# A change to a kernel

A Trainium2 kernel in raw Bass. Each change is traced through the code before it is run; then its result is given, and at the end why.

## The inputs

The reference program's inputs, by name, type and shape:

~~~text
x: float32 [6250, 128]
src: int32 [100000]
dst: int32 [100000]
edge_attr_16: float32 [100000, 16]
L0_gnn_Wk: float32 [128, 128]
L0_gnn_bk: float32 [128]
L0_gnn_Wq: float32 [128, 128]
L0_gnn_bq: float32 [128]
L0_gnn_Wv: float32 [128, 128]
L0_gnn_bv: float32 [128]
L0_gnn_Wa: float32 [128, 128]
L0_gnn_ba: float32 [128]
L0_gnn_rel_att: float32 [8, 16, 16]
L0_gnn_rel_msg: float32 [8, 16, 16]
L0_gnn_rel_pri: float32 [8]
L0_gnn_skip: float32 [1]
L1_gnn_We: float32 [16, 128]
L1_gnn_be: float32 [128]
L1_gnn_W1: float32 [4, 128, 128]
L1_gnn_b1: float32 [4, 128]
L1_gnn_W2: float32 [4, 128, 128]
L1_gnn_b2: float32 [4, 128]
L1_gnn_gamma: float32 [4, 128]
L1_gnn_beta: float32 [4, 128]
L2_gnn_W1: float32 [128, 128]
L2_gnn_b1: float32 [128]
L2_gnn_W2: float32 [128, 128]
L2_gnn_b2: float32 [128]
L3_gnn_W: float32 [128, 128]
L3_gnn_W_self: float32 [128, 128]
~~~

## The kernel

This version passes the check below. Parts that the changes do not touch are left out, as marked.

~~~python
from contextlib import ExitStack, contextmanager
import itertools
import numpy as np
import concourse.bass as bass
from concourse import mybir
def build_program(nc, t, out):
    f32, i32 = mybir.dt.float32, mybir.dt.int32
    ALU, ACT, AX = mybir.AluOpType, mybir.ActivationFunctionType, mybir.AxisListType
    ds = bass.ds
    P = 128
    N, D = t["x"].shape
    E, ED = t["edge_attr_16"].shape
    LAYERS = t["L1_gnn_W1"].shape[0]
    HEADS, DK = t["L0_gnn_rel_att"].shape[:2]
    J = 4
    CHUNK = J * P
    CHUNKS = -(-E // CHUNK)
    EP = CHUNKS * CHUNK
    WINDOWS = -(-N // P)
    NP = WINDOWS * P
    PAD_DST = NP - 1
    assert PAD_DST >= N
    STEPS = CHUNKS + WINDOWS - 1
    LAST = STEPS
# ... lines 25 to 31 stand in the diff
    COLS = D + HEADS + 1
    EPS = 1e-5
    FLOOR = -1.5e38
    CHUNK_, SLOT_, WIN_, GROUP_, END_ = (0, 255), (8, 7), (11, 63), (17, 7), (20, 1)
# ... lines 36 to 42 stand in the diff
    assert HALVES[-1][1] == GROUP
    N_ONEHOT = LAST + 2
    N_STEP = LAST + 1
    N_AGG = LAST + 1
    ctx = ExitStack()
    with ctx:
        def sb(name, shape, dt=f32):
            return ctx.enter_context(nc.sbuf_tensor(name, shape, dt))
        def pb(name, shape, dt=f32):
            return ctx.enter_context(nc.psum_tensor(name, shape, dt))
        def sem(name):
            return ctx.enter_context(nc.semaphore(name))
        def dram(name, shape, dt=f32):
            return nc.dram_tensor(name, shape, dt).ap()
# ... lines 57 to 61 left out
        tab_d = dram("node_rows", (2, NP, D))
        v_d = dram("value_rows_by_edge", (CHUNKS, P, J * D))
        score_d = dram("scores_by_edge", (EP * HEADS,))
        weight_d = dram("weights_by_edge", (EP * HEADS,))
# ... lines 66 to 71 stand in the diff
        kv_words = RING * J * 2 * D
        sums = sb("sums", [P, max(WINDOWS * AGGW, kv_words)])
# ... lines 74 to 84 stand in the diff
        dst_rows = rows[:, 0:RING * CHUNK].rearrange("p (s e) -> p s e", s=RING)
        vals = rows[:, :].rearrange("p (s j k) -> p s j k", s=RING, j=J)
        q_flat = q_res[:, :, :].rearrange("p w d -> p (w d)")
        gates = slots_of(q_flat)
        assert D == P
        SUM_, SLOTS_, COUNT_, ENDS_, ENDED_ = range(5)
        TURNS_ = LAST // UNROLL
        SUM_WORDS, ROW_WORDS = 8, 12
        away = sb("away", [P, (LAST + 4) * J])
        early = sb("early", [P, TURNS_ * (SUM_WORDS + ROW_WORDS)])
        sum_words = early[0:1, 0:TURNS_ * SUM_WORDS].bitcast(i32).rearrange("a (i n) -> a i n", n=SUM_WORDS)
        row_words = early[0:1, TURNS_ * SUM_WORDS:TURNS_ * (SUM_WORDS + ROW_WORDS)].bitcast(i32)\
            .rearrange("a (i n) -> a i n", n=ROW_WORDS)
        assert 4 * CHUNKS <= TURNS_ * (SUM_WORDS + ROW_WORDS)
        onehots = sb("onehots", [P, 4, J, P])
# ... lines 100 to 103 left out
        GROUP_WORDS = GROUP * D
        nodes = sb("nodes", [P, 3 * GROUP_WORDS])
        group_u = nodes[:, 0:GROUP_WORDS].rearrange("p (w d) -> p w d", d=D)
        group_t = nodes[:, GROUP_WORDS:2 * GROUP_WORDS]
        group_h = nodes[:, 2 * GROUP_WORDS:3 * GROUP_WORDS]
# ... lines 109 to 114 stand in the diff
        b_qkv = nodes[:, GROUP_WORDS + 2 * D:GROUP_WORDS + 5 * D].rearrange("p (a d) -> p a d", d=D)
        dst_flat = nodes[:, 2 * GROUP_WORDS:2 * GROUP_WORDS + FLAT]
        away_rows = nodes[:, 0:2 * CHUNK].rearrange("p (g e) -> p g e", g=2)
        assert 2 * CHUNK <= 2 * GROUP_WORDS
        prod = msg[:, 0, :, 0:D]
        part = sb("part", [P, 2, FH])
# ... lines 121 to 123 left out
        idx_all = sb("idx_all", [P, CHUNKS * J], i32)
# ... lines 125 to 155 left out
        cf = sb("cf", [P, 3, 2])
        wf = sb("wf", [P, 3, 2])
        div = sb("div", [P, WINDOWS])
        div_i = sb("div_i", [P, WINDOWS], i32)
        table_f = sb("table_f", [P, 3, 2])
        pos_f = sb("pos_f", [P, 3, 2])
# ... lines 162 to 167 stand in the diff
        mv = sb("mv", [P, WINDOWS, 2])
        rstd = sb("rstd", [P, WINDOWS])
# ... lines 170 to 201 left out
        ps_seg = [pb("ps_seg0", [P, 512]), pb("ps_seg1", [P, 512])]
        ps_big = [pb("ps_big0", [P, 512]), pb("ps_big1", [P, 512])]
        seg_four = ps_seg + ps_big
# ... lines 205 to 207 left out
        nothing = ps_seg[0][:, 0:1]
# ... lines 209 to 215 left out
        table_made = sem("table_made")
        table_stored = sem("table_stored")
# ... lines 218 to 220 left out
        words_loaded = sem("words_loaded")
# ... lines 222 to 258 left out
        edges_moved = sem("edges_moved")
        batches_moved = sem("batches_moved")
# ... lines 261 to 268 stand in the diff
        slot_free = sem("slot_free")
        rows_ready = sem("rows_ready")
        onehot_ready = sem("onehot_ready")
# ... lines 272 to 277 left out
        segsum_ready = sem("segsum_ready")
        agg_added = sem("agg_added")
# ... lines 280 to 282 left out
        agg_cleared = sem("agg_cleared")
# ... lines 284 to 289 left out
        node_turned = sem("node_turned")
# ... lines 291 to 293 left out
        node_mm2_ready = sem("node_mm2_ready")
        node_finished = sem("node_finished")
        group_done = sem("group_done")
        group_stored = sem("group_stored")
# ... lines 298 to 313 left out
        L1_PASS = 2
        CONV_PASS = L1_PASS + LAYERS
        LIN_PASS = CONV_PASS + 2
        GATE_TURNS = CHUNKS // UNROLL
        assert CHUNKS % UNROLL == 0 and UNROLL % 2 == 0 and GATE_TURNS < LAST // UNROLL
# ... lines 319 to 326 stand in the diff
        def one_before(value, count):
            return nc.s_assert_within(value - 1, 0, count - 2, skip_runtime_bounds_check_because="it is inside an If of value != 0")
        class Chain:
            def __init__(self, eng, semaphore, base=0):
                self.eng, self.sem, self.base, self.n = eng, semaphore, base, 0
            def __call__(self, ins, alone=False):
                ins.then_inc(self.sem, 1)
                self.n += 1
                if alone:
                    wait_alone(self.eng, "dve", self.sem, self.base + self.n)
                else:
                    self.eng.wait_ge(self.sem, self.base + self.n)
        load_no = itertools.count()
        class StepRow:
            def __init__(self, rows, at):
                self.rows, self.at = rows, at
            def get(self, field, most, step=0):
                shift, mask = field
                value = (self.rows[self.at + step] >> shift) & mask
                return nc.s_assert_within(value, 0, most, skip_runtime_bounds_check_because="the table holds no more")
            def ends(self, step):
                return (self.rows[self.at + step] >> END_[0]) != 0
        def each_step(eng, name, body, after=None, buffers=2, behind=None, turns=(0, LAST // UNROLL)):
            def load_rows(first):
                regs = [eng.alloc_register(f"{name}_row{i}_{next(load_no)}") for i in range(ROWS)]
                eng.load(regs, steps[0:1, ds(first, ROWS)])
                return [eng.snap(r, donate=True) for r in regs], regs
            def make_turn(i):
                rows_, regs = load_rows(i * UNROLL)
                for n in range(UNROLL):
                    body(i * UNROLL + (n + 1), (n + 1) % buffers, i * (UNROLL // 2) + (n + 1) // 2, StepRow(rows_, n + 1 + BEFORE))
                    if behind is not None and n + 1 in behind:
                        turn_ = StepRow(rows_, UNROLL + BEFORE)
                        with eng.If(turn_.ends(-1 - UNROLL)):
                            behind[n + 1](turn_.get(GROUP_, GROUPS - 1, -1 - UNROLL))
                if after is not None:
                    after(i * UNROLL + UNROLL, StepRow(rows_, UNROLL + BEFORE))
                for r in regs:
                    eng.free_register(r)
            begin, end = turns
            if begin == 0:
                rows_, regs = load_rows(0)
# ... lines 369 to 371 left out
            if end - begin == 1:
                make_turn(begin)
            else:
                with engine_loop(eng, begin, end) as i:
# ... lines 376 to 394 stand in the diff
            for r, value in zip(regs, words):
                eng.reg_alu(r, value, least, ALU.max)
            yield [up_to(eng.snap(r, donate=True), most) for r in regs]
            for r in regs:
                eng.free_register(r)
        def up_to(value, most):
            return nc.s_assert_within(value, 0, most, skip_runtime_bounds_check_because="the table holds no more")
# ... lines 402 to 424 left out
        def is_first(s):
            return isinstance(s, int) and s == 0
# ... lines 427 to 461 left out
        def _(sp):
# ... lines 463 to 503 left out
            sp.wait_ge(table_made, 1)
            sp.dma_start(steps_d.rearrange("(g p) -> p g", p=P), tabi[:, :]).then_inc(table_stored, 16)
            sp.wait_ge(table_stored, 16)
# ... lines 507 to 512 stand in the diff
                wait_alone(sp, "sp", qkv_kept, w + 1)
                sp.dma_start(kv_d[ds(w * P, P), :], kv_out[:, u, :]).then_inc(kv_stored[u], 16)
# ... lines 515 to 524 left out
            TURNS = CHUNKS // RING
# ... lines 526 to 528 left out
            def load_free(first, count):
                regs = [sp.alloc_register(f"free_at{i}_{next(load_no)}") for i in range(count)]
                sp.load(regs, free_at[0:1, ds(first, count)])
                return [sp.snap(r, donate=True) & 255 for r in regs], regs
            def chunk_pass(k, kind, read_sem, read_base, also=None):
                gathers = kind != "values"
                before = 0 if kind == "scores" else (k - 1) * TURNS
                gates_before = (k - L1_PASS) * TURNS
                def load_idx(turn, half):
                    sp.dma_start(idx_all[:, ds(turn * (RING * J), RING * J)].rearrange("p (c j) -> p c j", j=J),
                                 idx_by_turn[ds(turn, 1)].rearrange("g p c j -> p (g c) j")).then_inc(idx_loaded[half], 16)
                def fill(c, r):
                    if kind == "scores":
                        sp.dma_start(dst_rows[:, r, :], dst_by_chunk[ds(c, 1), 0, :].broadcast_to([P, CHUNK]))\
# ... lines 543 to 552 stand in the diff
                def spill(c, r, turn):
                    wait_alone(sp, "sp", rows_landed[r], (turn + 1) * (16 * J))
# ... lines 555 to 562 left out
                if kind in ("edges", "rows"):
                    wait_alone(sp, "sp", group_stored, (k - 1) * (16 * GROUPS))
                    wait_alone(sp, "sp", segsum_ready, N_STEP * sum_no(k))
                wait_alone(sp, "sp", read_sem, read_base)
                if kind == "scores":
                    load_idx(1, 1)
                for r in range(RING):
                    if gathers:
                        sp.sem_inc(slot_free, 1)
# ... lines 572 to 578 left out
                def make_turn(turn, half, more=True):
                    early = 0 if isinstance(turn, int) and turn == 1 else 1
                    freed, regs = load_free(turn * RING - (RING + early), RING + early)
                    for r in range(RING):
                        if kind == "scores":
                            wait_alone(sp, "sp", read_sem, freed[early + r])
                            sp.wait_ge(spilled[r], turn * 16).then_inc(slot_free, 1)
                        elif gathers:
                            sp.wait_ge(read_sem, freed[early + r] + read_base).then_inc(slot_free, 1)
                        else:
                            wait_alone(sp, "sp", read_sem, freed[early + r] + read_base)
                        fill(turn * RING + r, r)
                        if kind == "values" and r == 0 and more:
                            load_weights(turn + 1, 1 - half)
                        if kind == "scores":
                            follow(turn, r)
                            if r == 1 and early:
                                wait_alone(sp, "sp", score_added, freed[0])
                                store_scores(turn - 2)
                    if kind == "scores" and more:
                        load_idx(turn + 1, 1 - half)
                    for reg in regs:
                        sp.free_register(reg)
# ... lines 602 to 611 left out
            def load_words():
                sp.wait_ge(words_stored, 16)
                by_turn = lambda field, first, count: words_d[field:field + 1, first:first + LAST]\
# ... lines 615 to 633 left out
            sp.wait_ge(score_added, N_STEP)
# ... lines 635 to 642 left out
            sp.dma_start(away[:, :].rearrange("p (s j) -> p s j", j=J),
                         away_d[BEFORE:BEFORE + LAST + 4, :].rearrange("s (p j) -> p s j", j=J)).then_inc(away_loaded, 16)
# ... lines 645 to 647 left out
            def load_weights(turn, half):
                sp.dma_start(score[:, ds(turn * RING, RING), :], by_chunk(weight_d)[:, ds(turn * RING, RING), :])\
                    .then_inc(weights_loaded[half], 16)
# ... lines 651 to 658 left out
                    sp.dma_start(b2_row[:, n, :], one(t[name]).broadcast_to([P, D])).then_inc(layer_weights, 16)
            with sp.Fori(0, LAYERS) as l:
# ... lines 661 to 669 stand in the diff
            nc.gpsimd.memset(int_flat[:, :], PAD_DST)
            nc.gpsimd.memset(zeros[:, :], 0.0)
# ... lines 672 to 691 left out
            nc.gpsimd.affine_select(out=ident[:, :], in_=ident[:, :], compare_op=ALU.not_equal, fill=1.0,
                                    base=0, pattern=[[-1, P]], channel_multiplier=1).then_inc(consts_made, 1)
            with if_unsorted(pool, "pool"):
                pool.sem_inc(batches_moved, 1)
                with pool.Fori(0, FLAT) as i:
# ... lines 697 to 703 left out
                    pool.indirect_dma_start(attr_sorted_d, place, sort_attr, None).then_inc(edges_moved, 16)
                    wait_alone(pool, "pool", sources_moved, (i + 1) * 16)
                    wait_alone(pool, "pool", edges_moved, (i + 1) * 32)
                    pool.sem_inc(batches_moved, 1)
            def gather_pass(k, table, part_=0, gated=False):
# ... lines 709 to 718 stand in the diff
                    turn = pair * 2 + half
                    if first and r == 0:
                        pool.wait_ge(idx_loaded[half], (pair + 1) * 16)
                    wait_alone(pool, "pool", slot_free, before * RING + c + 1)
                    for j in range(J):
                        pool.indirect_dma_start(
                            target[:, r, j, :], None, table,
                            bass.IndirectOffsetOnAxis(ap=idx_all[:, c * J + j:c * J + j + 1], axis=0),
                            element_offset=part_ * (NP * D)).then_inc(rows_landed[r], 16)
                        if first:
                            if j == 0 and not (isinstance(c, int) and c < 2):
                                tell_rows((r - 2) % RING, turn if r >= 2 else turn - 1)
                        elif j == J - 2 and not is_first(c):
                            tell_rows((r - 1) % RING, turn if r >= 1 else turn - 1)
                for c in range(CHUNKS):
                    body(c, c % (2 * RING), c // (2 * RING))
                for r in range(RING - 2 if first else RING - 1, RING):
                    tell_rows(r, CHUNKS // RING - 1)
# ... lines 737 to 744 left out
            for g in range(2):
                pool.indirect_dma_start(away_rows[:, g, :], None, dst_d.rearrange("(c e) -> c e", e=CHUNK),
                                        bass.IndirectOffsetOnAxis(ap=chunk_of[:, g:g + 1], axis=0)).then_inc(away_fetched, 16)
            wait_alone(pool, "pool", weights_loaded[0], 16)
            nc.gpsimd.memset(vals[:, :, :, D + HEADS:COLS], 1.0).then_inc(ones_set, 1)
            def weigh(c, n, pair):
# ... lines 751 to 757 stand in the diff
                    out=vals[:, r, :, 0:D].rearrange("p j (h d) -> p j h d", d=DK),
                    in0=vals[:, r, :, 0:D].rearrange("p j (h d) -> p j h d", d=DK),
                    in1=score[:, ds(c, 1), :].rearrange("p c (j h a) -> p (c j) h a", h=HEADS, a=1)
                        .to_broadcast([P, J, HEADS, DK]),
                    op=ALU.mult).then_inc(weighted, 1)
# ... lines 763 to 773 stand in the diff
            pe.wait_ge(consts_made, 3)
            pe.wait_ge(order_counted, 1)
# ... lines 776 to 872 left out
            def chunk_words(flat_, slot, first, count):
                return flat_[:, ds(slot + first, count)]
# ... lines 875 to 899 left out
            with pe.Fori(0, LAYERS) as l:
# ... lines 901 to 934 left out
                def first_step(i, words):
                    with clamped(pe, words[5:6], 1, CHUNKS) as counts:
                        pe.wait_ge(rows_ready, row_base + counts[0])
# ... lines 938 to 940 left out
                def layer_steps(i, words, more):
                    told = [pe.compute_val(i * UNROLL + add_base + (n + 1)) for n in range(1, UNROLL + 1)]
                    marked = [pe.compute_val(i * UNROLL + mark_base + n) for n in range(1, UNROLL + 1)]
                    steps_to = UNROLL if more else UNROLL - 1
                    with clamped(pe, words[6:6 + steps_to], 1, CHUNKS) as counts:
                        landed = [pe.compute_val(row_base + c) for c in counts]
                    for n in range(1, UNROLL + 1):
                        u = n % 2
                        if more or n < UNROLL:
                            pe.wait_ge(rows_ready, landed[n - 1])
                            add_gates(up_to(words[n], (RING - 1) * SLOT), 1 - u, marked[n - 1])
                        else:
                            wait_alone(pe, "pe", onehot_ready, marked[n - 1])
                        sum_messages(u, told[n - 1])
                        part = {1: layer_turn, 2: layer_hidden, 3: layer_sum}.get(n)
# ... lines 956 to 958 left out
                for begin, end, more in ((0, TURNS_ - 1, True), (TURNS_ - 1, TURNS_, False)):
                    each_turn(pe, "pe", row_words, slice(0, 12), lambda i, words: layer_steps(i, words, more), (begin, end))
                for part in (layer_turn, layer_hidden, layer_sum):
                    part(GROUPS - 1)
            for i_conv in range(3):
# ... lines 964 to 969 stand in the diff
                        wait_alone(pe, "pe", node_t_ready, g * 4 + (n_conv * GROUPS * 2 + h + 2))
                        for i in range(a, b):
                            last = nc.tensor.transpose(ps_t[h][:, (i - a) * P:(i - a + 1) * P], self_u[:, i, :], ident[:, :])
                        last.then_inc(node_turned, 1)
                def conv_sum(g):
                    if i_conv < 2:
                        sum_products(n_conv, g, lambda i: [(of_window(group_t, i), w_conv[:, i_conv, :])],
                                     lambda h: wait_alone(pe, "pe", node_t_ready, g * 2 + (n_conv * GROUPS * 2 + h + 2)))
                    else:
# ... lines 979 to 1010 stand in the diff
            act.wait_ge(consts_made, 2)
            for dst, src in loads_once()[FIRST_LOADS:]:
# ... lines 1013 to 1040 left out
            act.sem_inc(gate_ready, 1)
# ... lines 1042 to 1175 left out
        def _(dve):
# ... lines 1177 to 1256 left out
            def divide(x, by, quotient, remainder):
                assert all((n * (65536 // by + 1)) >> 16 == n // by for n in range(256))
                whole_i, whole = div_i[0:x.shape[0], 0:x.shape[1]], div[0:x.shape[0], 0:x.shape[1]]
                chain(V.tensor_scalar(whole_i, x, float(65536 // by + 1), None, ALU.mult))
                chain(V.tensor_single_scalar(whole_i, whole_i, 16, ALU.arith_shift_right))
                chain(V.tensor_copy(whole, whole_i))
                if quotient is not None:
                    chain(V.tensor_copy(quotient, whole))
                chain(V.scalar_tensor_tensor(remainder, whole, -float(by), x, ALU.mult, ALU.add))
            slot_f, group_f, end_f = (table_f[:, n, :] for n in range(3))
# ... lines 1267 to 1276 left out
            V.tensor_copy(word[:, ENDED_, :], group_f).then_inc(words_made, 1)
            dve.wait_ge(words_made, 1)
            chain(V.scalar_tensor_tensor(end_f, end_f, float(1 << END_[0] - GROUP_[0]), group_f, ALU.mult, ALU.add))
            chain(V.scalar_tensor_tensor(end_f, end_f, float(1 << GROUP_[0] - WIN_[0]), wf[:, 0, :], ALU.mult, ALU.add))
# ... lines 1281 to 1286 stand in the diff
            spread = lambda a: a.rearrange("p (h a) -> p h a", a=1).to_broadcast([P, HEADS, DK])
            chain(V.tensor_tensor(by_head(w_qkv[:, 0, :]), by_head(w_qkv[:, 0, :]), spread(pri[:, :]), ALU.mult))
            chain(V.tensor_tensor(by_head(b_qkv[:, 0, :]), by_head(b_qkv[:, 0, :]), spread(pri[:, :]), ALU.mult))
# ... lines 1290 to 1319 left out
            def add_scores(count, u, c):
# ... lines 1321 to 1323 left out
                mine = score[:, ds(c, 1), :].rearrange("p c k -> p (c k)")
                V.tensor_tensor(mine, mine, part[:, u, :], ALU.add).then_inc(score_added, 1)
            def score_step(s, u, turn, row):
# ... lines 1327 to 1329 left out
                c, slot = row.get(CHUNK_, CHUNKS - 1), row.get(SLOT_, RING - 1)
# ... lines 1331 to 1399 left out
                chain(V.scalar_tensor_tensor(b_e[:, :, h], from_right, carry[:, 1, h:h + 1], b_e[:, :, h], ALU.add, ALU.max))
                V.tensor_tensor(a_e[:, :, h], score_e[:, :, h], b_e[:, :, h], ALU.subtract).then_inc(shifted, 1)
# ... lines 1402 to 1409 stand in the diff
            def sum_pass(k, start, finish, depth, halves=2):
                n_ = sum_no(k)
                base = dve.snap(n_ * N_STEP)
                wait_alone(dve, "dve", agg_cleared, n_ * GROUPS)
                dve.sem_inc(agg_added, 1)
                dve.wait_ge(segsum_ready, base)
                for n in range(depth):
                    mark_step(n * J, n)
                def end_group(g):
                    wait_alone(dve, "dve", node_mm2_ready, (n_ * GROUPS + g) * 2 + 2)
                    finish(g)
                def steps_of(i, words):
                    upto = [dve.compute_val(i * UNROLL + base + n) for n in range(UNROLL + 2)]
                    for n in range(1, UNROLL + 1):
                        mine = sums[:, ds(up_to(words[n - 1], (WINDOWS - 1) * AGGW), D)]
                        at = i * (UNROLL * J) + (n - 1 + depth) * J
                        dve.wait_ge(agg_added, upto[n])
                        dve.lower_ap(mine)
                        dve.lower_ap(away[:, ds(at, J)])
                        dve.wait_ge(segsum_ready, upto[n])
                        V.tensor_tensor(mine, mine, seg_four[(n - 1) % depth][:, 0:D], ALU.add).then_inc(agg_added, 1)
                        mark_step(at, (n - 1) % depth)
                    with dve.If(words[4] != 0), clamped(dve, words[5:6], 0, GROUPS - 1) as group:
                        end_group(group[0])
                    with dve.If(words[6] != 0), clamped(dve, words[7:8], 0, GROUPS - 1) as group:
                        g = group[0]
                        wait_alone(dve, "dve", node_turned, (n_ * GROUPS + g) * 2 + (g * (halves - 2) + 1))
# ... lines 1437 to 1442 stand in the diff
                return a[:, ds(g * GROUP + first, end - first), :]
            def summed(h, banks=ps_t):
                first, end = HALVES[h]
# ... lines 1446 to 1567 left out
            for i in range(3):
# ... lines 1569 to 1575 left out
                def finish_conv(g):
                    do = Chain(dve, group_chain[2 + i], g * OPS_CONV[i])
                    if i == 2:
                        V.tensor_tensor(of_half(x_res, g, 0), of_half(x_res, g, 0), summed(0), ALU.add)
                        V.tensor_tensor(of_half(x_res, g, 1), of_half(x_res, g, 1), summed(1), ALU.add).then_inc(node_finished, 1)
                        wait_alone(dve, "dve", node_finished, sum_no(k) * GROUPS + g + 2)
                        dve.sem_inc(group_done, 1)
                    else:
# ... lines 1584 to 1588 left out
                        dve.sem_inc(node_finished, 1)
                        do(V.tensor_tensor(grp(h_res, g), grp(h_res, g), down(b_conv[:, i, :]), ALU.add), alone=True)
                        if i == 0:
                            V.scalar_tensor_tensor(grp(h_res, g), grp(h_res, g), 0.0, across(dinv[:, ds(g * GROUP, GROUP)]),
                                                   ALU.max, ALU.mult).then_inc(group_done, 1)
                        else:
                            do(V.scalar_tensor_tensor(grp(x_res, g), grp(h_res, g), 0.0, grp(x_res, g), ALU.max, ALU.add),
                               alone=True)
# ... lines 1597 to 1603 stand in the diff
        'L2_gnn_b1', 'L2_gnn_W2', 'L2_gnn_b2', 'L3_gnn_W', 'L3_gnn_W_self']
def kernel(**inputs):
# ... lines 1606 to 1618 left out
~~~

## The check

Each version is built for the chip and then run in the instruction-level simulator with its race detector on. The run must end, and the outputs must be finite and agree with the reference within bounds. A version can fail by a data race, a semaphore race, a deadlock, NaN or inf, wrong values, a read of memory that it has not written, or a refusal by the build. The simulator fills memory that was never written with NaN and refuses most reads of bytes that still belong to an earlier tile.

## Change 1, to the kernel above

~~~diff
--- before.py
+++ after.py
@@ -25,7 +25,8 @@
     assert STEPS % 2 == 0 and CHUNKS % 4 == 0 and WINDOWS % 2 == 1
     RING = 7
     GROUP = 7
-    assert CHUNKS % RING == 0 and WINDOWS % GROUP == 0
+    WIDE = 2 * RING
+    assert CHUNKS % RING == 0 and CHUNKS % WIDE == 0 and WINDOWS % GROUP == 0
     FLAT = EP // P
     FH = J * HEADS
     AGGW = D + HEADS + 1
@@ -36,7 +37,7 @@
     UNROLL = 4
     BEFORE = 1
     ROWS = 2 * UNROLL
-    assert LAST % UNROLL == 0 and GROUP >= UNROLL
+    assert LAST % UNROLL == 0 and GROUP >= UNROLL and LAST // UNROLL % 2 == 1
     assert CHUNKS <= 255 and RING <= 7 and WINDOWS < 63 and WINDOWS // GROUP < 8
     assert LAST + ROWS <= 2 * P
     HALVES = ((0, 4), (4, 7))
@@ -66,6 +67,7 @@
         attr_sorted_d = dram("edge_attr_sorted", (EP, ED))
         gate_d = dram("gates_by_edge", (CHUNKS, P, J * D))
         words_d = dram("step_words_by_field", (5, 2 * P), i32)
+        wide_d = dram("wide_slots_by_step", (2 * P,), i32)
         away_d = dram("distances_by_step", (2 * P, CHUNK))
         x_res = sb("x_res", [P, WINDOWS, D])
         h_res = sb("h_res", [P, WINDOWS, D])
@@ -74,11 +76,16 @@
         agg = sums[:, 0:WINDOWS * AGGW].rearrange("p (w k) -> p w k", k=AGGW)
         kv_rows = sums[:, 0:kv_words].rearrange("p (s j d) -> p s j d", s=RING, j=J)
         score = sb("score", [P, CHUNKS, FH])
-        q_res = sb("q_res", [P, WINDOWS + 1, D])
+        SLOT = J * COLS
+        Q_WORDS = (WINDOWS + 1) * D
+        stock = sb("stock", [P, Q_WORDS + RING * SLOT])
+        q_res = stock[:, 0:Q_WORDS].rearrange("p (w d) -> p w d", d=D)
         scan_a = q_res[:, :, :].rearrange("p w d -> p (w d)")[:, 0:FLAT * HEADS]
         scan_b = sums[:, 0:FLAT * HEADS]
-        rows = sb("rows", [P, RING * J * COLS])
-        SLOT = J * COLS
+        rows = stock[:, Q_WORDS:Q_WORDS + RING * SLOT]
+        wide_rows = stock[:, Q_WORDS - (WIDE - RING) * SLOT:Q_WORDS + RING * SLOT]
+        wide_ring = wide_rows.rearrange("p (s k) -> p s k", s=WIDE)[:, :, 0:CHUNK].rearrange("p s (j d) -> p s j d", j=J)
+        assert (WIDE - RING) * SLOT <= Q_WORDS
         slots_of = lambda flat: flat[:, 0:RING * SLOT].rearrange("p (s k) -> p s k", s=RING)[:, :, 0:CHUNK]\
             .rearrange("p s (j d) -> p s j d", j=J)
         ring = slots_of(rows[:, :])
@@ -109,6 +116,14 @@
         score_words = score[:, :, :].rearrange("p c k -> p (c k)")
         self_u = score_words[:, 0:GROUP_WORDS].rearrange("p (w d) -> p w d", d=D)
         self_t = score_words[:, GROUP_WORDS:2 * GROUP_WORDS]
+        marks_odd = score_words[:, 2 * GROUP_WORDS:2 * GROUP_WORDS + J * CHUNK].rearrange("p (u j n) -> p u j n", u=4, j=J)
+        ROW_TURN, SUM_TURN = 12, 8
+        words_at = 2 * GROUP_WORDS + J * CHUNK
+        row_turns = score_words[0:1, words_at:words_at + TURNS_ * ROW_TURN].bitcast(i32)\
+            .rearrange("a (i n) -> a i n", n=ROW_TURN)
+        sum_turns = score_words[0:1, words_at + TURNS_ * ROW_TURN:words_at + TURNS_ * (ROW_TURN + SUM_TURN)].bitcast(i32)\
+            .rearrange("a (i n) -> a i n", n=SUM_TURN)
+        assert words_at + TURNS_ * (ROW_TURN + SUM_TURN) <= CHUNKS * FH
         node_u = nodes[:, 0:2 * D].rearrange("p (u d) -> p u d", d=D)
         node_t = nodes[:, GROUP_WORDS:GROUP_WORDS + 2 * D].rearrange("p (u d) -> p u d", d=D)
         w_qkv = nodes[:, 2 * D:5 * D].rearrange("p (a d) -> p a d", d=D)
@@ -162,6 +177,7 @@
         tabi = sb("tabi", [P, 2], i32)
         word = sb("word", [P, 5, 2], i32)
         chunk_of = sb("chunk_of", [P, 2], i32)
+        wide_of = sb("wide_of", [P, 2], i32)
         base_of = sb("base_of", [P, 2])
         steps = sb("steps", [1, 2 * P], i32)
         ones_row = sb("ones_row", [P, P])
@@ -261,8 +277,8 @@
         sort_reloaded = sem("sort_reloaded")
         idx_loaded = [sem("idx_loaded0"), sem("idx_loaded1")]
         rows_landed = [sem(f"rows_landed{r}") for r in range(RING)]
-        gates_landed = [sem(f"gates_landed{r}") for r in range(RING)]
-        values_landed = [sem(f"values_landed{r}") for r in range(RING)]
+        wide_landed = [sem(f"wide_landed{r}") for r in range(WIDE - RING)] + rows_landed
+        slot_loaded = [sem(f"slot_loaded{r}") for r in range(RING)]
         spilled = [sem(f"spilled{r}") for r in range(RING)]
         dst_row_landed = [sem(f"dst_row_landed{r}") for r in range(RING)]
         dst_row_ready = sem("dst_row_ready")
@@ -319,8 +335,10 @@
         sum_no = lambda k: k - 1
         WORD_LOADS = 11
         N_ODD = LAST + 3
-        onehot_no = lambda k, s: k * N_ONEHOT + s + (1 if isinstance(k, int) and k == 0 else N_ODD - N_ONEHOT + 1)\
-            + (2 * (k - CONV_PASS) if isinstance(k, int) and k > CONV_PASS else 0)
+        onehot_no = lambda k, s: k * N_ONEHOT + s + (1 if isinstance(k, int) and k == 0 else N_ODD - N_ONEHOT + 1)
+        conv_mark = lambda k, s: onehot_no(CONV_PASS, 0) + (k - CONV_PASS) * LAST + s
+        TURN_LOADS = 11
+        turn_no = lambda k: N_STEP * (CONV_PASS - 1) + (k - CONV_PASS) * TURNS_
         GROUPS = WINDOWS // GROUP
         def wait_alone(eng, name, semaphore, value):
             eng.wait_ge(semaphore, value).then_inc(waits_alone[name], 1)
@@ -376,19 +394,19 @@
                     make_turn(i)
         def engine_loop(eng, first, end):
             return eng.Fori(first, end)
+        def one_turn(eng, name, table, columns, i, body):
+            regs = [eng.alloc_register(f"{name}_word{n}_{next(load_no)}") for n in range(columns.stop - columns.start)]
+            eng.load(regs, table[0:1, ds(i, 1), columns].rearrange("a i n -> a (i n)"))
+            body(i, [eng.snap(r, donate=True) for r in regs])
+            for r in regs:
+                eng.free_register(r)
         def each_turn(eng, name, table, columns, body, turns=(0, LAST // UNROLL)):
-            def make_turn(i):
-                regs = [eng.alloc_register(f"{name}_word{n}_{next(load_no)}") for n in range(columns.stop - columns.start)]
-                eng.load(regs, table[0:1, ds(i, 1), columns].rearrange("a i n -> a (i n)"))
-                body(i, [eng.snap(r, donate=True) for r in regs])
-                for r in regs:
-                    eng.free_register(r)
             begin, end = turns
             if end - begin == 1:
-                make_turn(begin)
+                one_turn(eng, name, table, columns, begin, body)
             else:
                 with engine_loop(eng, begin, end) as i:
-                    make_turn(i)
+                    one_turn(eng, name, table, columns, i, body)
         @contextmanager
         def clamped(eng, words, least, most):
             regs = [eng.alloc_register(f"clamped{n}_{next(load_no)}") for n in range(len(words))]
@@ -507,6 +525,8 @@
             sp.dma_start(steps[0:1, :], steps_d.rearrange("(a s) -> a s", a=1)).then_inc(steps_loaded, 16)
             sp.wait_ge(words_made, 1)
             sp.dma_start(words_d.rearrange("f (g p) -> p f g", p=P), word[:, :, :]).then_inc(words_stored, 16)
+            sp.wait_ge(table_made, 2)
+            sp.dma_start(wide_d.rearrange("(g p) -> p g", p=P), wide_of[:, :]).then_inc(table_stored, 16)
             sp.dma_start(tab_d[1].rearrange("(p w) d -> p (w d)", p=P),
                          score[:, :, :].rearrange("p c k -> p (c k)")[:, 0:WINDOWS * D]).then_inc(table_cleared, 16)
             def store_kv(w, u, turn):
@@ -543,10 +563,10 @@
                             .then_inc(dst_row_landed[r], 16)
                     if kind == "edges":
                         sp.dma_start(gates[:, r, :, :], gate_d[ds(c, 1)].rearrange("c p (j d) -> p (c j) d", d=D))\
-                            .then_inc(gates_landed[r], 16)
+                            .then_inc(slot_loaded[r], 16)
                     if kind == "values":
                         sp.dma_start(vals[:, r, :, 0:D], v_d[ds(c, 1)].rearrange("c p (j d) -> p (c j) d", d=D))\
-                            .then_inc(values_landed[r], 16)
+                            .then_inc(slot_loaded[r], 16)
                 def tell_dst_row(r, turn):
                     wait_alone(sp, "sp", dst_row_landed[r], (turn + 1) * 16)
                     sp.sem_inc(dst_row_ready, 1)
@@ -661,9 +681,40 @@
                 k = l + L1_PASS
                 chunk_pass(k, "edges", gates_added, l * N_STEP, also=lambda: layer_loads(l))
             sp.wait_ge(gates_added, LAYERS * N_STEP)
+            sp.wait_ge(table_stored, 32)
+            by_turn = lambda field, first, turns, count: words_d[field:field + 1, first:first + turns * UNROLL]\
+                .rearrange("a (i n) -> a i n", n=UNROLL)[:, :, 0:count]
+            for to, source in (
+                (row_turns[0:1, :, 0:4], wide_d[BEFORE:BEFORE + LAST].rearrange("(a i n) -> a i n", a=1, n=UNROLL)),
+                (row_turns[0:1, :, 4:8], by_turn(COUNT_, BEFORE, TURNS_, 4)),
+                (row_turns[0:1, :, 8:9], by_turn(ENDS_, 0, TURNS_, 1)),
+                (row_turns[0:1, :, 9:10], by_turn(ENDED_, 0, TURNS_, 1)),
+                (row_turns[0:1, 1:TURNS_, 10:11], by_turn(ENDS_, 0, TURNS_ - 1, 1)),
+                (row_turns[0:1, 1:TURNS_, 11:12], by_turn(ENDED_, 0, TURNS_ - 1, 1)),
+                (sum_turns[0:1, :, 0:4], by_turn(SUM_, BEFORE, TURNS_, 4)),
+                (sum_turns[0:1, 1:TURNS_, 4:5], by_turn(ENDS_, 0, TURNS_ - 1, 1)),
+                (sum_turns[0:1, 1:TURNS_, 5:6], by_turn(ENDED_, 0, TURNS_ - 1, 1)),
+                (sum_turns[0:1, :, 6:7], by_turn(ENDS_, UNROLL, TURNS_, 1)),
+                (sum_turns[0:1, :, 7:8], by_turn(ENDED_, UNROLL, TURNS_, 1)),
+            ):
+                sp.dma_start(to, source).then_inc(words_loaded, 16)
+            def conv_slots(k):
+                begun = turn_no(k)
+                wait_alone(sp, "sp", group_stored, (k - 1) * (16 * GROUPS))
+                wait_alone(sp, "sp", segsum_ready, begun)
+                for r in range(WIDE):
+                    sp.sem_inc(slot_free, 1)
+                def free_turn(turn):
+                    freed, regs = load_free(turn * RING - WIDE, RING)
+                    for r in range(RING):
+                        sp.wait_ge(segsum_ready, ((freed[r] + (UNROLL - 1)) >> (UNROLL.bit_length() - 1)) + begun)\
+                            .then_inc(slot_free, 1)
+                    for reg in regs:
+                        sp.free_register(reg)
+                with engine_loop(sp, 2, TURNS) as turn:
+                    free_turn(turn)
             for n in range(3):
-                k = CONV_PASS + n
-                chunk_pass(k, "rows", segsum_ready, N_STEP * sum_no(k))
+                conv_slots(CONV_PASS + n)
             sp.wait_ge(out_stored, 16 * (GROUPS + 1))
         @block.gpsimd
         def _(pool):
@@ -709,10 +760,10 @@
                 first = isinstance(k, int) and k == 0
                 target = kv_rows if first else ring
                 before = 0 if first else (k - 1) * (CHUNKS // RING)
-                gates_before = (k - L1_PASS) * (CHUNKS // RING)
+                gates_before = (k - L1_PASS + 1) * (CHUNKS // RING)
                 def tell_rows(r, turn):
                     if gated:
-                        wait_alone(pool, "pool", gates_landed[r], (gates_before + turn + 1) * 16)
+                        wait_alone(pool, "pool", slot_loaded[r], (gates_before + turn + 1) * 16)
                     pool.wait_ge(rows_landed[r], (before + turn + 1) * (16 * J)).then_inc(rows_ready, 1)
                 def body(c, n, pair):
                     half, r = divmod(n, RING)
@@ -751,7 +802,7 @@
                 half, r = divmod(n, RING)
                 if r == 0:
                     wait_alone(pool, "pool", weights_loaded[half], (pair + 1) * 16)
-                wait_alone(pool, "pool", values_landed[r], (pair * 2 + half + 1) * 16)
+                wait_alone(pool, "pool", slot_loaded[r], (pair * 2 + half + 1) * 16)
                 nc.gpsimd.tensor_copy(vals[:, r, :, D:D + HEADS],
                                       score[:, ds(c, 1), :].rearrange("p c (j h) -> p (c j) h", h=HEADS))
                 nc.gpsimd.tensor_tensor(
@@ -763,11 +814,26 @@
             each_chunk(pool, 2 * RING, weigh)
             pool.wait_ge(weighted, CHUNKS)
             tables = tab_d.rearrange("t n d -> (t n) d")
+            def gather_wide(k, table, part_):
+                uses = (k - CONV_PASS) * (CHUNKS // WIDE)
+                landed_before = (0, (LAYERS + 1) * (CHUNKS // RING) * (16 * J))
+                def tell_rows(c):
+                    pool.wait_ge(wide_landed[c % WIDE], landed_before[c % WIDE // RING] + (uses + c // WIDE + 1) * (16 * J)).then_inc(rows_ready, 1)
+                for c in range(CHUNKS):
+                    wait_alone(pool, "pool", slot_free, (k - 1) * CHUNKS + c + 1)
+                    for j in range(J):
+                        pool.indirect_dma_start(
+                            wide_ring[:, c % WIDE, j, :], None, table,
+                            bass.IndirectOffsetOnAxis(ap=idx_all[:, c * J + j:c * J + j + 1], axis=0),
+                            element_offset=part_ * (NP * D)).then_inc(wide_landed[c % WIDE], 16)
+                        if j == J - 2 and c > 0:
+                            tell_rows(c - 1)
+                tell_rows(CHUNKS - 1)
             with pool.Fori(0, LAYERS // 2) as two:
                 for n in range(2):
                     gather_pass(two * 2 + (L1_PASS + n), tables, n, gated=True)
             for n in range(3):
-                gather_pass(CONV_PASS + n, tables, (LAYERS + n) % 2)
+                gather_wide(CONV_PASS + n, tables, (LAYERS + n) % 2)
         @block.tensor
         def _(pe):
             pe.sem_inc(node_turned, 1)
@@ -964,6 +1030,7 @@
                 k = CONV_PASS + i_conv
                 n_conv = sum_no(k)
                 def conv_turn(g):
+                    wait_alone(pe, "pe", node_finished, n_conv * GROUPS + g + 1)
                     turn_group(n_conv, g, 2 if i_conv < 2 else 4)
                 def conv_self(g):
                     for h, (a, b) in enumerate(HALVES):
@@ -979,32 +1046,48 @@
                         sum_products(n_conv, g, lambda i: [(of_window(group_t, i), w_conv[:, 2, :]),
                                                                     (of_window(self_t, i), w_conv[:, 3, :])],
                                      lambda h: wait_alone(pe, "pe", node_t_ready, g * 4 + (n_conv * GROUPS * 2 + h + 4)))
-                def sum_rows(slot, u, marked):
+                def sum_rows(slot, n, half, marked):
+                    marks = onehots if half == 0 else marks_odd
                     pe.wait_ge(onehot_ready, marked)
                     for j in range(J):
-                        last = nc.tensor.matmul(seg_four[u][:, 0:D], onehots[:, u, j, :], chunk_words(rows, slot, j * D, D),
-                                                start=j == 0, stop=j == J - 1)
-                    last.then_inc(segsum_ready, 1)
-                pe.wait_ge(rows_ready, n_conv * CHUNKS + 1)
-                sum_rows(0, 0, onehot_no(k, 0))
-                def conv_steps(i, words):
-                    marked = [pe.compute_val(i * UNROLL + onehot_no(k, n)) for n in range(1, UNROLL + 1)]
-                    with clamped(pe, words[5:5 + UNROLL], 1, CHUNKS) as counts:
+                        last = nc.tensor.matmul(ps_seg[half][:, n * D:n * D + D], marks[:, n, j, :],
+                                                chunk_words(wide_rows, slot, j * D, D), start=j == 0, stop=j == J - 1)
+                    if n == UNROLL - 1:
+                        last.then_inc(segsum_ready, 1)
+                def conv_steps(i, words, half):
+                    marked = [pe.compute_val(i * UNROLL + conv_mark(k, n)) for n in range(UNROLL)]
+                    with clamped(pe, words[4:4 + UNROLL], 1, CHUNKS) as counts:
                         landed = [pe.compute_val(c + n_conv * CHUNKS) for c in counts]
-                    for n in range(1, UNROLL + 1):
-                        slot = up_to(words[n - 1], (RING - 1) * SLOT)
-                        pe.wait_ge(rows_ready, landed[n - 1])
+                    for n in range(UNROLL):
+                        slot = up_to(words[n], (WIDE - 1) * SLOT)
+                        pe.wait_ge(rows_ready, landed[n])
                         for j in range(J):
-                            pe.lower_ap(chunk_words(rows, slot, j * D, D))
-                        sum_rows(slot, n % 4, marked[n - 1])
-                        part = parts.get(n)
-                        if part is not None:
+                            pe.lower_ap(chunk_words(wide_rows, slot, j * D, D))
+                        sum_rows(slot, n, half, marked[n])
+                        if i_conv == 2 and n == 1 and not is_first(i):
                             with pe.If(words[10] != 0), clamped(pe, words[11:12], 0, GROUPS - 1) as group:
-                                part(group[0])
-                parts = {1: conv_turn, 2: conv_sum} if i_conv < 2 else {1: conv_turn, 2: conv_self, 3: conv_sum}
-                each_turn(pe, "pe", row_words, slice(0, 12), conv_steps)
-                for n in sorted(parts):
-                    parts[n](GROUPS - 1)
+                                conv_self(group[0])
+                    if not is_first(i):
+                        with pe.If(words[10] != 0), clamped(pe, words[11:12], 0, GROUPS - 1) as group:
+                            conv_sum(group[0])
+                        with pe.If(words[8] != 0), clamped(pe, words[9:10], 0, GROUPS - 1) as group:
+                            conv_turn(group[0])
+                def last_parts(i, words):
+                    with pe.If(words[0] != 0), clamped(pe, words[1:2], 0, GROUPS - 1) as group:
+                        if i_conv == 2:
+                            conv_self(group[0])
+                        conv_sum(group[0])
+                if i_conv == 0:
+                    pe.wait_ge(words_loaded, 16 * (WORD_LOADS + TURN_LOADS))
+                each_turn(pe, "pe", row_turns, slice(0, 10), lambda i, words: conv_steps(0, words, 0), (0, 1))
+                with engine_loop(pe, 0, TURNS_ // 2) as two:
+                    for half in (1, 0):
+                        one_turn(pe, "pe", row_turns, slice(0, 12), two * 2 + (2 - half), lambda i, words: conv_steps(i, words, half))
+                each_turn(pe, "pe", row_turns, slice(8, 10), last_parts, (TURNS_ - 1, TURNS_))
+                conv_turn(GROUPS - 1)
+                if i_conv == 2:
+                    conv_self(GROUPS - 1)
+                conv_sum(GROUPS - 1)
         @block.scalar
         def _(act):
             act.sem_inc(node_t_ready, 1)
@@ -1281,6 +1364,8 @@
             chain(V.scalar_tensor_tensor(end_f, end_f, float(1 << WIN_[0] - SLOT_[0]), slot_f, ALU.mult, ALU.add))
             chain(V.scalar_tensor_tensor(tabi[:, :], end_f, float(1 << SLOT_[0]), cf[:, 0, :], ALU.mult, ALU.add))
             dve.sem_inc(table_made, 1)
+            divide(cf[:, 0, :], WIDE, None, slot_f)
+            V.tensor_scalar(wide_of[:, :], slot_f, float(SLOT), None, ALU.mult).then_inc(table_made, 1)
             dve.wait_ge(params_loaded, 16 * len(loads_once()))
             chain(V.tensor_scalar(pri[:, :], pri[:, :], float(DK) ** -0.5, None, ALU.mult))
             by_head = lambda a: a.rearrange("p (h d) -> p h d", d=DK)
@@ -1402,8 +1487,8 @@
             dve.wait_ge(shifted, HEADS)
             add_skip(EARLY, GROUPS)
             chain(V.tensor_copy(numbers, iota_f[:, :]))
-            def mark_step(at, u):
-                V.scalar_tensor_tensor(onehots[:, u, :, :],
+            def mark_step(at, u, marks=onehots):
+                V.scalar_tensor_tensor(marks[:, u, :, :],
                                        numbers.rearrange("p (a n) -> p a n", a=1).to_broadcast([P, J, P]), 0.0,
                                        away[:, ds(at, J)].rearrange("p (j a) -> p j a", a=1).to_broadcast([P, J, P]),
                                        ALU.add, ALU.is_equal).then_inc(onehot_ready, 1)
@@ -1437,6 +1522,49 @@
                         wait_alone(dve, "dve", agg_added, upto[UNROLL + 1])
                         start(g)
                 each_turn(dve, "dve", sum_words, slice(0, 8), steps_of)
+                end_group(GROUPS - 1)
+            def conv_pass(k, start, finish, halves):
+                n_ = sum_no(k)
+                base = n_ * N_STEP
+                wait_alone(dve, "dve", agg_cleared, n_ * GROUPS)
+                dve.sem_inc(agg_added, 1)
+                dve.wait_ge(segsum_ready, turn_no(k))
+                for n in range(2 * UNROLL):
+                    mark_step(n * J, n % UNROLL, (onehots, marks_odd)[n // UNROLL])
+                def start_group(g, added):
+                    wait_alone(dve, "dve", node_turned, (n_ * GROUPS + g) * 2 + (g * (halves - 2) + 1))
+                    wait_alone(dve, "dve", agg_added, added)
+                    start(g)
+                def end_group(g):
+                    wait_alone(dve, "dve", node_mm2_ready, (n_ * GROUPS + g) * 2 + 2)
+                    finish(g)
+                def steps_of(i, words, half, ahead=True):
+                    upto = [dve.compute_val(i * UNROLL + base + n) for n in range(1, UNROLL + 2)]
+                    dve.wait_ge(segsum_ready, dve.compute_val(i + (turn_no(k) + 1)))
+                    for n in range(UNROLL):
+                        mine = sums[:, ds(up_to(words[n], (WINDOWS - 1) * AGGW), D)]
+                        dve.wait_ge(agg_added, upto[n])
+                        V.tensor_tensor(mine, mine, ps_seg[half][:, n * D:n * D + D], ALU.add).then_inc(agg_added, 1)
+                    for n in range(UNROLL if ahead else 0):
+                        mark_step(i * (UNROLL * J) + (n + 2 * UNROLL) * J, n, (onehots, marks_odd)[half])
+                    if is_first(i):
+                        return
+                    with dve.If(words[4] != 0), clamped(dve, words[5:6], 0, GROUPS - 1) as group:
+                        end_group(group[0])
+                    with dve.If(words[6] != 0), clamped(dve, words[7:8], 0, GROUPS - 1) as group:
+                        start_group(group[0], upto[UNROLL])
+                def last_end(i, words):
+                    with dve.If(words[0] != 0), clamped(dve, words[1:2], 0, GROUPS - 1) as group:
+                        end_group(group[0])
+                if k == CONV_PASS:
+                    dve.wait_ge(words_loaded, 16 * (WORD_LOADS + TURN_LOADS))
+                one_turn(dve, "dve", sum_turns, slice(0, 4), 0, lambda i, words: steps_of(0, words, 0))
+                with engine_loop(dve, 0, TURNS_ // 2 - 1) as two:
+                    for half in (1, 0):
+                        one_turn(dve, "dve", sum_turns, slice(0, 8), two * 2 + (2 - half), lambda i, words: steps_of(i, words, half))
+                for n, half in ((TURNS_ - 2, 1), (TURNS_ - 1, 0)):
+                    one_turn(dve, "dve", sum_turns, slice(0, 8), n, lambda i, words: steps_of(i, words, half, ahead=False))
+                one_turn(dve, "dve", row_turns, slice(8, 10), TURNS_ - 1, last_end)
                 end_group(GROUPS - 1)
             def of_half(a, g, h):
                 first, end = HALVES[h]
@@ -1597,7 +1725,7 @@
                             normalise(do, x_res, g)
                             V.tensor_scalar(grp(h_res, g), group_y[:, :, :], 0.0, None, ALU.max).then_inc(group_done, 1)
                     assert do.n == OPS_CONV[i]
-                sum_pass(k, start_conv, finish_conv, 4, 2 if i < 2 else 4)
+                conv_pass(k, start_conv, finish_conv, 2 if i < 2 else 4)
 _INS = ['x', 'src', 'dst', 'edge_attr_16', 'L0_gnn_Wk', 'L0_gnn_bk', 'L0_gnn_Wq', 'L0_gnn_bq', 'L0_gnn_Wv', 'L0_gnn_bv',
         'L0_gnn_Wa', 'L0_gnn_ba', 'L0_gnn_rel_att', 'L0_gnn_rel_msg', 'L0_gnn_rel_pri', 'L0_gnn_skip', 'L1_gnn_We',
         'L1_gnn_be', 'L1_gnn_W1', 'L1_gnn_b1', 'L1_gnn_W2', 'L1_gnn_b2', 'L1_gnn_gamma', 'L1_gnn_beta', 'L2_gnn_W1',
~~~

### Trace

1. Hunks, in order.
- Constants: `WIDE = 14`, asserts on `CHUNKS % WIDE` and odd `TURNS_`.
- DRAM `wide_d`.
- `q_res` and `rows` merge into `stock`; `wide_rows` and `wide_ring` overlay the tail of `q_res` plus `rows`.
- `marks_odd`, `row_turns`, `sum_turns` are placed inside `score`.
- `wide_of` is added.
- Semaphores: seven `wide_landed` are added; `slot_loaded` replaces `gates_landed` and `values_landed`.
- `onehot_no` is shortened; `conv_mark`, `turn_no`, `TURN_LOADS` are added.
- `one_turn` is factored out.
- SP stores `wide_of`; `fill` uses `slot_loaded`; SP issues 11 table loads and `conv_slots`.
- Pool: `gates_before` gains 1; `weigh` waits on `slot_loaded`; `gather_wide`.
- PE: `conv_turn` waits on `node_finished`; four steps go into one `ps_seg[half]`.
- DVE: computes `wide_of`; `mark_step` takes `marks`; `conv_pass`.

2. Sizes. `CHUNKS` divides by 28; `WINDOWS` is 7 times an odd number, below 56. With `FH = 32`, the store of `WINDOWS * D` words from `score` and `LAST + ROWS <= 256` fit `CHUNKS = 196`, `WINDOWS = 49`. This is inferred. Then `LAST = 244`, `TURNS_ = 61` (odd), `GROUPS = 7`, `SLOT = 4 * 137 = 548`. `words_at = 1792 + 2048 = 3840`, and 3840 + 1220 = 5060 <= 6272. `7 * 548 = 3836 <= 6400`. SBUF grows by `wide_of` only, and the semaphore count is unchanged.

3. `slot_loaded`. Values increment it 28 times per slot, and `weigh` waits `(pair*2+half+1)*16`. Edge pass k then starts from 28·16·(k−1), which is `gates_before = (k - L1_PASS + 1) * 28`. Pool has waited for each slot's last value count before its first gated wait. The counts agree.

4. `table_made` and `table_stored`. DVE does `sem_inc(table_made, 1)` and later `then_inc(table_made, 1)`, in that order. SP waits for 1, then 2. SP passes `table_stored >= 16` before issuing the second store, so 32 means both landed. Is the overwrite of `slot_f` safe? Its reader, the chained `scalar_tensor_tensor(end_f, ..., slot_f, ...)`, is waited for by `chain`. `divide` chains its last op before `tensor_scalar` reads `slot_f`. Values stay within 255·4682, below 2^24.

5. `wide_landed`. `landed_before[1] = (LAYERS+1)*28*64` counts pass 0 plus the layer gathers on `rows_landed`. Slot 7 at c = 7 waits for that plus 64; slot 0 at c = 14 waits for 128. `slot_free`: earlier passes give 196·(LAYERS+1) = (CONV_PASS−1)·196, and each conv pass gives 14 + 26·7 = 196, matching `(k-1)*CHUNKS + c + 1`.

6. Freeing slots. In the old code `freed + base` on `segsum_ready` meant `freed` steps done. Now one increment covers four steps, and the wait is `ceil(freed/4) + begun`. For `freed = 5` the wait is 2 turns, 8 steps. `load_free(turn*7 - 14, 7)` at turn 2 reads chunks 0 to 6, which free the slots for chunks 14 to 20. No cycle arises: a turn spans at most four chunks, well inside 14 slots. `turn_no(k)` matches 61 increments per pass.

7. The new table loads into `score`. The only waits printed before them are `gates_added >= LAYERS * N_STEP` and `table_stored >= 32`. They write words 3840 to 5059 of partition 0. The last printed reader of those words is `weigh`, several passes back; SP waited on `group_stored` in the edge passes. Whether the layer passes use that part of `score` is in lines left out. `words_loaded` counts 11 + 11 DMAs, and both engines wait for the full 22·16. Row 0 of `row_turns[:, :, 10:12]` and `sum_turns[:, :, 4:6]` is never written; PE's turn 0 loads `slice(0, 10)` and DVE's loads `slice(0, 4)`, so neither reads it. `by_turn(ENDS_, UNROLL, 61, 1)` ends at 248 <= 256.

8. PSUM banks. PE turn i writes `ps_seg[i % 2]` in four groups at columns n·128. The Trainium skill, "PSUM — Partial Sum Buffer", says `first_mm` clears the written-bits of the bank, not the data. Each group is complete before the next `start`, so earlier sums remain readable. Does PE rewrite a bank while DVE reads it? Turn i+2 waits on `conv_mark(k, 4(i+2)+n)`, marks issued in DVE's turn i after its four adds. That is later in the same FIFO queue, and the old `sum_pass` paired add and mark alike. DVE reads only after `segsum_ready >= turn_no + i + 1`. Marks overwrite `marks[half]` after that same wait. Marks per pass: 8 + 59·4 = 244 = `LAST`, matching `conv_mark`.

9. `agg_added`. Per pass 1 + 244 = 245 = `N_STEP`; `upto[n] = 4i + base + n + 1` waits for the previous add. The last group: old DVE turn 60 read ENDS at row 244 (`SUM` fields presumably the same `by_turn` offsets), and the new one reads `by_turn(ENDS_, UNROLL)` index 60 = row 244. The start of group 6 is kept.

10. Group pipeline. Let a group g end be flagged at row 4m. DVE starts it in turn m−1 (`words[6]`, row 4(i+1)). PE turns it at the end of turn m (`words[8]`, row 4i), and sums it at the end of turn m+1 (`words[10]`, row 4(i−1)). DVE ends it in turn m+1 (`words[4]`), waiting on `node_mm2_ready` from PE's turn m+1, whose marks came from DVE's turn m−1. That closes. PE's new wait needs `node_finished >= n_conv*GROUPS + g + 1`, the finish of g−1 (the printed wait `+ g + 2` follows the finish of g). If g is flagged one turn after g−1, PE turn m+1 does `conv_sum(g-1)`, then waits; DVE ends g−1 in turn m+1, but starts g in turn m, before finishing g−1. `start_group` waits only on `node_turned` of g−1, made at PE turn m. No cycle. A group needs at least 7 steps, and about 35 on average.

11. Tail. If a group is flagged at row 240, PE's turn 60 turns it, `last_parts` sums it and DVE's `last_end` finishes it, but after `start_group(6)` in turn 60; `start` waits only on `node_turned`. PE then turns and sums group 6. Consistent.

12. `wide_ring` over `q_res`. The gates live at `q_flat[0:3836]`; wide slots 0 to 6 occupy words 2564 to 6399, overlapping gate slots 4 to 6. Gathers wait on `slot_free`, given after `group_stored`, `segsum_ready >= begun` and `gates_added`. Gate reads are complete. Any use of `q_res` during the conv passes is in lines left out.

13. `marks_odd` is written by DVE after `segsum_ready >= turn_no(k)` and lies above `self_t`, below `words_at`. Its first write precedes the `words_loaded` wait? It comes inside `conv_pass` before that wait, but the bytes are disjoint from the tables. `ps_seg[0]` is also `nothing`; its use is left out. Whether `ps_t` aliases a segment bank is left out; the old depth of 4 used all of `seg_four`, so `ps_t` lay elsewhere.

14. Builder. PE holds 12 words, 4 marks and 4 counts, as before. The one-word columns lower to per-element descriptors, as the existing word loads with `by_turn` suggest. DVE drops the `lower_ap` calls, which affects register timing only as far as printed.

15. Weighing. No printed line gives a certain fault; all counts close. The riskiest new access is PE's rewrite of `ps_seg[half]` two turns later, closed by `pe.wait_ge(onehot_ready, marked)` on marks issued after the adds; next is the gather into `q_res`, closed by the `slot_free` wait. The forecast is a pass.

Verdict before the run: it passes the check (chance of passing: 62 in 100).

### Result

The version passed the check. It also gave the right result on a Trainium2 chip.

## Why change 1 passed

A near version failed with a data race:

~~~text
PsumBankConflict: PSUM bank conflict (core 0): PE WRITE(ps_seg0) and the earlier DVE READ(ps_seg0) both use PSUM bank 0, partitions 0-31, and nothing orders them: the earlier instruction is DVE instruction #5560 and engine PE is only synchronized with DVE instructions through #5555.
Prior Instruction I-25744 : DVE TensorTensor out=[dt.float32@sums_set:R[DVE_tmp_25742][[7168, 128], [1, 128]]] in=[dt.float32@sums_set:R[DVE_tmp_25742][[7168, 128], [1, 128]], dt.float32@ps_seg0_set+384:[[512, 128], [1, 128]]] op=AluOpType.add  update:S[agg_added]++1
[cut]
~~~

From that version to this one:

~~~diff
--- before.py
+++ after.py
@@ -1544,12 +1544,8 @@
                     for n in range(UNROLL):
                         mine = sums[:, ds(up_to(words[n], (WINDOWS - 1) * AGGW), D)]
-                        at = i * (UNROLL * J) + (n + 2 * UNROLL) * J
                         dve.wait_ge(agg_added, upto[n])
-                        dve.lower_ap(mine)
-                        if ahead:
-                            dve.lower_ap(away[:, ds(at, J)])
                         V.tensor_tensor(mine, mine, ps_seg[half][:, n * D:n * D + D], ALU.add).then_inc(agg_added, 1)
-                        if ahead:
-                            mark_step(at, n, (onehots, marks_odd)[half])
+                    for n in range(UNROLL if ahead else 0):
+                        mark_step(i * (UNROLL * J) + (n + 2 * UNROLL) * J, n, (onehots, marks_odd)[half])
                     if is_first(i):
                         return
~~~

The weak point is the reuse of `ps_seg[half]`. Four steps now share one bank at columns `n * D`, and PE rewrites that bank two turns later. Its only printed gate against DVE's reads is `pe.wait_ge(onehot_ready, marked)`. The rule comes from the Trainium skill, "PSUM — Partial Sum Buffer": two engines on one bank × quadrant collide even on disjoint columns, so the guard must cover the bank.

In this version `for n in range(UNROLL if ahead else 0): mark_step(...)` stands after all four adds. The mark that releases PE's step 0 therefore follows the last read of the bank in VectorE's FIFO queue.

In the near version `mark_step(at, n, ...)` followed each add. Mark 0 released PE's write to columns 0 to 127 while adds 1 to 3 still had to read the same bank. The message fits: the prior read is `ps_seg0_set+384`, which is n = 3, at DVE #5560, and PE is synchronized only through #5555. That is likely mark 0, since add 1, mark 1, add 2, mark 2 and add 3 make five more instructions.

`sum_pass` keeps the same interleaving in the passing kernel. There `seg_four[(n - 1) % depth]` gives each step its own bank, so a mark follows that bank's only read; the remaining calls of `sum_pass` and the body of PE's `sum_messages` are in lines left out.

The trace in hindsight. Step 8 decided it: the marks of turn i+2 are issued "after its four adds", and 8 + 59·4 = 244 recounts. One clause there is false: "the old `sum_pass` paired add and mark alike". `sum_pass` issues one mark after each add, with one bank per step; that order on a shared bank is what failed in the near version.

Steps 10 and 11 are wrong that `start_group` waits only on `node_turned`: it also waits on `agg_added`, and with `halves` = 4 its count of 4 per group takes in the two increments of `conv_self` for g−1, which PE makes in turn m+1, not turn m. Step 2's sizes were inferred; the row of 7168 in the message matches `kv_words` = 7·4·2·128. Steps 7, 9, 12 and 13 rested on left-out lines or a guess. The pass settles them for this input: no conflicting use of `score`, `q_res`, `nothing` or `ps_t` showed.

To carry over. When a change packs several steps into one PSUM bank, check that the increment which releases the first rewriting matmul comes after the last read of any column of that bank, not only of the columns being rewritten.
